# A change to a kernel

A Trainium2 kernel in raw Bass. Each change is traced through the code before it is run; then its result is given, and at the end why.

## The inputs

From the reference program:

~~~python
kernel_name = 'mk_xattn_ffn_d1_seqx_r8_38d9ca'
~~~

The reference program's inputs, by name, type and shape:

~~~text
x: float32 [8, 256, 256]
ctx_2048: float32 [8, 1601, 256]
L0_xattn_W_fc: float32 [256, 256]
L0_xattn_b_fc: float32 [256]
L0_xattn_W_q: float32 [256, 256]
L0_xattn_b_q: float32 [256]
L0_xattn_W_k: float32 [256, 256]
L0_xattn_b_k: float32 [256]
L0_xattn_W_v: float32 [256, 256, 1, 1]
L0_xattn_b_v: float32 [256]
L0_ffn_gate_w: float32 [256, 8]
L0_ffn_base_gate_up: float32 [256, 1024]
L0_ffn_base_down: float32 [512, 256]
L0_ffn_expert_gate_up: float32 [8, 256, 1024]
L0_ffn_expert_down: float32 [8, 512, 256]
~~~

## The kernel

This version passes the check below. Parts that the changes do not touch are left out, as marked.

~~~python
# ... lines 1 to 3 stand in the diff
F32 = mybir.dt.float32
F32R = mybir.dt.float32r
I32 = mybir.dt.int32
U32 = mybir.dt.uint32
ALU = mybir.AluOpType
ACT = mybir.ActivationFunctionType
AX = mybir.AxisListType
P = 128
B = 8
NQ = 256
NK = 1601
D = 256
KC = D // P
H = 16
DH = D // H
PAIRS = H // 2
EPS = 1e-5
QT = NQ // P
KT = -(-NK // P)
GROUPS = 4
GP = PAIRS // GROUPS
GQ = 2 * GP * QT
PHASES = B * GROUPS
VS = DH + 1
GV = 2 * GP * VS
VW = GV + 32 - VS
CHUNKS = [(0, 384, 0), (384, 384, 0), (768, 384, 0), (1151, 450, 1)]
CW = max(w for _, w, _ in CHUNKS)
CP = -(-CW // 8) * 8
# ... lines 33 to 38 stand in the diff
    return min(P, NK - kt * P)
def chunk_tiles(c):
    last = KT if c == len(CHUNKS) - 1 else 3 * c + 3
    return [(kt, kt * P - CHUNKS[c][0], key_rows(kt)) for kt in range(3 * c, last)]
# ... lines 43 to 92 left out
ORDER = [x for step in STEP for x in step]
AHEAD = ORDER[ORDER.index("tm"):].count("S")
def phase_items(steps):
    items, n = [], AHEAD
    for step in steps:
# ... lines 98 to 107 left out
    assert n in (AHEAD, SCORES + AHEAD), n
    return items
ITEMS, LATE_ITEMS, LAST_ITEMS = [phase_items(steps) for steps in (STEP, LATE, LAST)]
def items_in(p):
    return ITEMS if p < LATE_FROM else LATE_ITEMS if p + 1 < PHASES else LAST_ITEMS
# ... lines 113 to 119 stand in the diff
        return p + 6 < PHASES
    if kind in ("p", "v"):
        return p + 5 < PHASES
    if kind in ("S1", "tm"):
# ... lines 124 to 128 left out
    if kind in ("stat", "norm"):
        return b > 0
    if kind in ("out", "prev", "accout"):
        return p > 0
    return True
def items_of(b, g, s):
    p, items = GROUPS * b + g, []
    for at, kind, arg in items_in(p)[s]:
        if at not in (None, g) or not active(b, g, kind):
# ... lines 138 to 141 left out
            items += [("prev", kt) for kt in left_over(p - 1)]
    if (p, s) in EXTRA:
# ... lines 144 to 160 stand in the diff
        self.n, self.later, self.bank = n, later, n % BANKS
    def count(self, value, each):
        return value if self.later is None else value + each * self.later
# ... lines 164 to 183 left out
def before_unit(u):
    return Unit(PRE_AT[u])
# ... lines 186 to 198 stand in the diff
    v_at = nc.dram_tensor("v_at", [B, P, KT, H * VS], F32).ap()
    with ExitStack() as ctx:
        def sb(name, shape, dt):
            return ctx.enter_context(nc.sbuf_tensor(name, shape, dt))
        def sem(name):
            return ctx.enter_context(nc.semaphore(name))
# ... lines 205 to 210 stand in the diff
        prob = t.prob
# ... lines 212 to 214 left out
        mx = sb("mx", [P, 2, GQ, len(RANGES)], F32)
        mxr = sb("mxr", [P, GQ], F32)
        mrow = sb("mrow", [GQ, P], F32R)
        st = [ctx.enter_context(nc.psum_tensor(f"st{i}", [P, 4 * NQ], F32)) for i in range(2)]
        acc = ctx.enter_context(nc.psum_tensor("acc", [P, 512], F32))
        side = [ctx.enter_context(nc.psum_tensor(f"side{i}", [P, 512], F32)) for i in range(BANKS)]
        side_full = sem("side_full")
        side_free = [sem(f"side_free{i}") for i in range(BANKS)]
        raw_in, xin_in = t.raw_in, t.xin_in
        hi_c = sem("hi_c")
        lo_c = sem("lo_c")
        hi_f = sem("hi_f")
        lo_f = sem("lo_f")
# ... lines 228 to 233 stand in the diff
        v_in = [sem(f"v_in{g}") for g in range(GROUPS)]
# ... lines 235 to 245 left out
        xhi_done = sem("xhi_done")
        xlo_done = sem("xlo_done")
# ... lines 248 to 265 left out
        w_in = [sem(f"w_in{i}") for i in range(3)]
# ... lines 267 to 283 stand in the diff
            if known(value):
                eng.wait_ge(s, value)
        def unit_full(eng, u):
            eng.wait_ge(side_full, u.full())
        def unit_out(eng, u):
# ... lines 289 to 294 stand in the diff
            for q in range(QT):
                mm = pe.transpose(side[u.bank][:, q * P:(q + 1) * P], xn[:, q, k * P:(k + 1) * P], t.ident[:, :])
            mm.then_inc(side_full, 1)
        def pe_fc_x(pe, u, b):
            pe.wait_ge(xlo_done, b + 1)
# ... lines 300 to 323 left out
        def pe_half(pe, u, c, m, wi, hi, lo):
            bank_free(pe, u)
            w = CHUNKS[c][1]
            i = 0
            for k in range(KC):
                for wt, mov in ((t.whi, hi), (t.whi, lo), (t.wlo, hi)):
                    mm = pe.matmul(side[u.bank][:, 0:w], wt[:, wi, k, m * P:(m + 1) * P], mov[:, k, 0:w],
                                   start=(i == 0), stop=(i == 3 * KC - 1))
                    i += 1
# ... lines 333 to 345 stand in the diff
                    for a, wt in ((fhi, t.whi), (fhi, t.wlo), (flo, t.whi)):
# ... lines 347 to 349 left out
            mm.then_inc(side_full, 1)
# ... lines 351 to 360 stand in the diff
        def pe_turn_max(pe, u, p):
            pe.wait_ge(mx_done, p + 1)
            bank_free(pe, u)
            pe.transpose(side[u.bank][0:GQ, 0:P], mxr[:, :], t.ident[:, :]).then_inc(side_full, 1)
# ... lines 365 to 414 left out
        def act_turned_rows(act, u, b):
# ... lines 416 to 419 left out
            act.activation(k.xt[:, :, :], turned, ACT.Copy).then_inc(side_free[u.bank], 1)
# ... lines 421 to 424 left out
        def act_gate_high(act):
            act.wait_ge(gate_in, 16)
            act.activation(k.gwh[:, :, :], k.gw[:, :, :], ACT.Copy).then_inc(gate_hi_done, 1)
# ... lines 428 to 431 left out
        def act_exp(act, p, g, s):
# ... lines 433 to 438 stand in the diff
            unit_full(act, u)
            after(act, xlo_done, b)
            act.activation(xr[:, k, :], side[u.bank][:, 0:NQ], ACT.Copy).then_inc(side_free[u.bank], 1)
        def act_high_x(act, u_turn):
            for u in u_turn:
                unit_out(act, u)
            act.activation(xhi[:, :, :], xr[:, :, :], ACT.Copy).then_inc(xhi_done, 1)
        def act_fc_x(act, u):
            unit_full(act, u)
            for m in range(KC):
                op = act.activation(xfc[:, m, :], side[u.bank][:, m * NQ:(m + 1) * NQ], ACT.Relu,
                                    bias=t.bias[:, 0, m:m + 1])
            op.then_inc(side_free[u.bank], 1)
        def act_proj_x(act, u, b):
            unit_full(act, u)
            after(act, q_out, 16 * b)
            for m in range(KC):
                op = act.activation(xparts[:, 0, m, :], side[u.bank][:, m * NQ:(m + 1) * NQ], ACT.Identity,
# ... lines 457 to 486 stand in the diff
                dst = vst[0:rows, 2 * i + j:2 * i + j + k, :].rearrange("p k (h s) -> p k h s", s=VS)
# ... lines 488 to 495 left out
        def dve_statistics(dve, b):
            dve.wait_ge(x1_ready, GROUPS * (b + 1))
# ... lines 498 to 505 left out
        def dve_normalise_rows(dve, b, u_turn):
# ... lines 507 to 509 left out
            for q in range(QT):
                i = QT * b + q
                dve.tensor_scalar(xn[:, q, :], res[:, q, :], k.mv[:, i, 0:1], k.rstd[:, i:i + 1],
                                  ALU.subtract, ALU.mult).then_inc(rows_done, 1)
        def dve_low_last(dve, u):
# ... lines 515 to 522 stand in the diff
                dve.tensor_scalar(xn[:, q, :], xin[:, q, :], mean, rstd, ALU.subtract, ALU.mult).then_inc(xn_done, 1)
# ... lines 524 to 530 left out
        def dve_resid_x(dve, u, b):
            unit_full(dve, u)
            after(dve, res_in, b)
# ... lines 534 to 540 stand in the diff
               .then_inc(side_free[u.bank], 1)
        def dve_score(dve, u, p, n):
            r, hq = divmod(n, GQ)
# ... lines 544 to 550 stand in the diff
                unit_out(dve, u)
            dve.tensor_reduce(mxr[:, :], mx[:, p % 2, :, :], AX.X, ALU.max).then_inc(mx_done, 1)
        def dve_acc_out(dve, p):
            dve.wait_ge(pv_done, KT * (p + 1))
            after(dve, x1_ready, p)
            dve.tensor_copy(accsb[:, :], acc[:, 0:NQ]).then_inc(acc_out, 1)
        def dve_out(dve, u, p, b, g):
            unit_full(dve, u)
            o = side[u.bank][:, 0:NQ].rearrange("p (q j s) -> p q j s", q=QT, s=32)
            dve.reciprocal(rec[:, :, :], o[:, :, :, DH]).then_inc(rec_done, 1)
# ... lines 561 to 566 left out
            r = res[:, :, g * 4 * DH:(g + 1) * 4 * DH]
# ... lines 568 to 573 stand in the diff
        def pool_fc_low(pool, q, c):
            w = CHUNKS[c][1]
# ... lines 576 to 581 stand in the diff
                .then_inc(xlo_done, 1)
# ... lines 583 to 633 left out
        def sp_lent_free(sp):
            b, g = divmod(LENT_FROM - 1, GROUPS)
# ... lines 636 to 670 stand in the diff
            if g == 0:
                sp.wait_ge(q_out, 16 * (b + 1))
            pairs = slice(GP * g, GP * g + GP)
            for i, part in enumerate((0, 0, 1)):
                for j in range(2):
                    r = 16 * j
                    sp.dma_start(t.qst[32 * i + r:32 * i + r + 16, pairs, j * NQ:(j + 1) * NQ].bitcast(F32),
                                 rows_of(q_at, b, part)[r:r + 16, pairs, :]).then_inc(qst_in[g], 16)
        def sp_load_keys(sp, b, g, o, end, s):
            pairs = slice(GP * g, GP * g + GP)
            for i, part in ((1, 1), (0, 0), (2, 0)):
# ... lines 682 to 694 stand in the diff
            sp.dma_start(t.v[:, g, 0:KT - 1, 0:GV], v_at[b][:, 0:KT - 1, cols]).then_inc(v_in[g], 16)
# ... lines 696 to 699 left out
        def sp_store(sp, b):
            sp.wait_ge(x1_ready, GROUPS * (b + 1))
            sp.dma_start(x1[b].rearrange("(t p) d -> p t d", p=P), res[:, :, :]).then_inc(x1_out, 16)
        def behind(b, g, n):
            return (b + (g + n) // GROUPS, (g + n) % GROUPS)
# ... lines 705 to 721 left out
        def rows_unit(b):
            p = [p for (p, s), item in EXTRA.items() if item == ("rows", b)][0]
            at, g = divmod(p, GROUPS)
            return body_unit(at, at, g, "rows", b)
# ... lines 726 to 764 stand in the diff
                        p, last = GROUPS * b + g, GROUPS * at + g
# ... lines 766 to 811 left out
            def _(pool):
                pool.memset(t.ident[:, :], 0.0).then_inc(set_done, 1)
                pool.memset(t.half[:, :], -0.5).then_inc(set_done, 1)
                pool.wait_ge(set_done, 2)
                pool.affine_select(out=t.ident[:, :], in_=t.ident[:, :], compare_op=ALU.not_equal, fill=1.0,
# ... lines 817 to 838 stand in the diff
                        c = behind(b, g, 6)[1]
# ... lines 840 to 843 left out
                        if g == 1 and at > 0:
# ... lines 845 to 850 stand in the diff
                            pool_piece(pool, p - WEIGHTS_FROM)
# ... lines 852 to 868 left out
            def _(act):
                for i, bias in enumerate(t.bias_in):
# ... lines 871 to 877 stand in the diff
                        act_turned_x(act, before_unit((kind, q, arg)), 0, arg)
# ... lines 879 to 882 left out
                    elif kind == "xp":
# ... lines 884 to 905 stand in the diff
                        for s in range(KT):
                            act_exp(act, p, g, s)
                            for kind, arg in items_of(at, g, s):
                                if kind == "xchi":
                                    act_high_x(act, [body_unit(b, at, g, "xturn", k) for k in range(KC)])
                                elif kind == "chi":
# ... lines 912 to 918 stand in the diff
                                    act_fc_x(act, body_unit(b, at, g, kind, arg))
# ... lines 920 to 936 left out
                act_turned_last(act, Unit(AT_END + B))
# ... lines 938 to 967 stand in the diff
                    elif kind == "p":
                        dve_proj(dve, before_unit((kind, q, arg)), q, q % len(CHUNKS), arg)
                    elif kind == "S":
# ... lines 971 to 982 stand in the diff
                                    dve_proj_x(dve, body_unit(b, at, g, kind, arg), b + 1)
# ... lines 984 to 1007 left out
            def _(pe):
                for kind, q, arg in PRE:
# ... lines 1010 to 1019 left out
                    elif kind == "f":
                        if q == 0:
                            pe.wait_ge(w_lo_done, 1)
                        pe_fc(pe, before_unit((kind, q, arg)), q, c, arg)
                    elif kind == "p":
                        if q == 0:
                            pe.wait_ge(w_lo_done, 3)
                        pe_proj(pe, before_unit((kind, q, arg)), q, c, arg)
                    elif kind == "v":
                        pe_val(pe, before_unit((kind, q, arg)), q, c, arg)
# ... lines 1030 to 1044 stand in the diff
                        for s in range(KT):
                            pe_transposed_scores(pe, p, g, s)
                            for kind, arg in items_of(at, g, s):
# ... lines 1048 to 1064 left out
                                    pe_val(pe, body_unit(b, at, g, kind, arg), p + 5, behind(b, g, 5)[1], arg)
                                elif kind in ("S1", "S2"):
# ... lines 1067 to 1073 stand in the diff
                                    pe_out(pe, body_unit(b, at, g, kind, arg), p - 1)
                                elif kind == "rows":
# ... lines 1076 to 1085 left out
E = 8
# ... lines 1087 to 1089 left out
T = N // P
# ... lines 1091 to 1108 left out
ROW = D + 2
# ... lines 1110 to 1129 left out
        def sb(name, shape, dt=F32):
            return ctx.enter_context(nc.sbuf_tensor(name, shape, dt))
        def sem(name):
            return ctx.enter_context(nc.semaphore(name))
# ... lines 1134 to 1154 left out
        below, ones = [ranking[:, 2 + i, 0:P] for i in range(2)]
# ... lines 1156 to 1170 left out
        tiles = [sb(f"tiles{i}", [P, E]) for i in range(2)]
# ... lines 1172 to 1183 left out
        py = [bank(f"py{i}") for i in range(4)]
# ... lines 1185 to 1224 left out
        def after(eng, s, value):
            if value > 0:
                eng.wait_ge(s, value)
# ... lines 1228 to 1242 left out
        def shared_sum(eng, c, some=range(TQ)):
# ... lines 1244 to 1636 left out
def attend(nc, t, k, x, ctx_t, w_fc, b_fc, w_q, b_q, w_k, b_k, w_v, b_v, x1, rows_at, gate_w, gate_up, down, w_at,
           slot_x, acc):
    with ExitStack() as ctx:
        def sb(name, shape, dt):
            return ctx.enter_context(nc.sbuf_tensor(name, shape, dt))
        t.kst = sb("kst", [P, PAIRS, NK], F32R)
        t.qst = sb("qst", [P, PAIRS, 2 * NQ], F32R)
        t.v = sb("v", [P, GROUPS, KT, VW], F32)
        t.prob = sb("prob", [P, KT, 4 * NQ], F32)
        t.bias = sb("bias", [P, 3, KC], F32)
        t.bias_in = [b_fc, b_q, b_k]
        t.bv = sb("bv", [P, D], F32)
        t.ident = k.ident
        t.stats = sb("stats", [P, B * QT, 6], F32)
# ... lines 1651 to 1662 stand in the diff
        attention(nc, t, k, x, ctx_t, x1, rows_at, gate_w, gate_up, down, w_at, slot_x, acc)
def program(nc, x, ctx_t, w_fc, b_fc, w_q, b_q, w_k, b_k, w_v, b_v, gate_w, gate_up, down, out):
# ... lines 1665 to 1670 left out
        def sb(name, shape, dt=F32):
            return ctx.enter_context(nc.sbuf_tensor(name, shape, dt))
        k.ident = sb("ident", [P, P])
        k.mv = sb("mv", [P, T, 2])
        k.rstd = sb("rstd", [P, T])
# ... lines 1676 to 1711 left out
        with nc.sbuf_tensor("lent", [P, taken], F32):
# ... lines 1713 to 1738 left out
~~~

## The check

Each version is built for the chip and then run in the instruction-level simulator with its race detector on. The run must end, and the outputs must be finite and agree with the reference within bounds. A version can fail by a data race, a semaphore race, a deadlock, NaN or inf, wrong values, a read of memory that it has not written, or a refusal by the build. The simulator fills memory that was never written with NaN and refuses most reads of bytes that still belong to an earlier tile. The race detector takes semaphore waits and drains, with what follows from them, as order. Queue order serves between TensorE's matmuls and transposes, except in the row-tile case below; on another engine it does not order a compute instruction's write after an earlier compute instruction's read, whatever the distance. It also counts as data races, when nothing orders them, two engines on one PSUM bank and 32-partition quadrant, reads included; two matmuls from different row tiles of one tiling mode into one bank and quadrant; and two Pool instructions in which different Q7 cores both read or both write the same 16 partitions, the cores being counted from each operand's start partition. A wait on an engine's compute instruction covers its earlier compute instructions. Most reads of SBUF or PSUM bytes last written under another tensor's name are refused, padding included.

## Change 1, to the kernel above

~~~diff
--- before.py
+++ after.py
@@ -1,3 +1,4 @@
+import math
 from contextlib import ExitStack
 import concourse.bass as bass
 from concourse import mybir
@@ -33,6 +34,7 @@
 CT = 4
 VALUE_STORES = 2 * len(CHUNKS) + 1
 RANGES = [(0, 402), (402, 400), (802, 400), (NK - 400, 400)]
+FIRST_RANGES = [(0, 384), (384, 384), (768, 384), (1151, 450)]
 SCORES = len(RANGES) * GQ
 BANKS = 3
 def key_rows(kt):
@@ -113,7 +115,7 @@
 def left_over(p):
     done = [arg for step in items_in(p) for _, kind, arg in step if kind == "V"]
     return range(len(done), KT)
-NO_BANK = ("chi", "fhi", "xchi", "V", "prev", "accout", "stat", "norm")
+NO_BANK = ("chi", "fhi", "xchi", "V", "prev", "accout", "stat", "norm", "w")
 def active(b, g, kind):
     p = GROUPS * b + g
     if kind in ("f", "chi", "fhi"):
@@ -144,17 +146,21 @@
         at = ([kind in ("V", "prev") for kind, _ in items] + [True]).index(True)
         items.insert(at, EXTRA[p, s])
     return items
-PRE = [("chi", 0, 0), ("f", 0, 0), ("f", 0, 1), ("xturn", 0, 0), ("xturn", 0, 1), ("xchi", 0, 0), ("chi", 1, 0),
-       ("fhi", 0, 0), ("xfc", 0, 0), ("f", 1, 0), ("f", 1, 1), ("chi", 2, 0), ("xp", 0, 0),
-       ("p", 0, 0), ("p", 0, 1), ("v", 0, 0), ("v", 0, 1), ("fhi", 1, 0), ("xres", 0, 0),
-       ("f", 2, 0), ("f", 2, 1), ("chi", 3, 0), ("p", 1, 0), ("p", 1, 1), ("v", 1, 0), ("v", 1, 1), ("fhi", 2, 0),
-       ("f", 3, 0), ("f", 3, 1), ("chi", 4, 0), ("p", 2, 0), ("p", 2, 1), ("v", 2, 0), ("v", 2, 1), ("fhi", 3, 0)]
-PRE += [("f", 4, 0), ("S", 0, 0), ("f", 4, 1), ("chi", 5, 0), ("S", 0, 1), ("p", 3, 0), ("S", 0, 2), ("p", 3, 1),
-        ("S", 0, 3), ("v", 3, 0), ("S", 0, 4), ("v", 3, 1), ("fhi", 4, 0), ("S", 0, 5), ("S", 0, 6), ("S", 0, 7)]
-PRE += [("f", 5, 0), ("S", 0, 8), ("f", 5, 1), ("S", 0, 9), ("p", 4, 0), ("S", 0, 10), ("p", 4, 1), ("S", 0, 11),
-        ("v", 4, 0), ("S", 0, 12), ("v", 4, 1), ("fhi", 5, 0), ("S", 0, 13), ("S", 0, 14), ("S", 0, 15)]
-PRE += [("S", 1, n) for n in range(AHEAD - 3)] + [("S", 0, n) for n in range(2 * GQ, SCORES)]
-PRE += [("S", 1, AHEAD - 3), ("S", 1, AHEAD - 2), ("tm", 0, 0), ("S", 1, AHEAD - 1)]
+PRE = [("chi", 0, 0), ("w", 0, 0), ("f", 0, 0), ("chi", 1, 0), ("f", 0, 1), ("xturn", 0, 0), ("xturn", 0, 1),
+       ("xchi", 0, 0), ("fhi", 0, 0), ("f", 1, 0), ("w", 0, 1), ("xfc", 0, 0), ("f", 1, 1), ("w", 0, 2),
+       ("xp", 0, 0), ("chi", 2, 0), ("fhi", 1, 0),
+       ("p", 0, 0), ("p", 0, 1), ("v", 0, 0), ("v", 0, 1), ("xres", 0, 0), ("f", 2, 0), ("f", 2, 1), ("chi", 3, 0),
+       ("p", 1, 0), ("p", 1, 1), ("fhi", 2, 0), ("v", 1, 0), ("v", 1, 1),
+       ("f", 3, 0), ("S", 0, 0), ("S", 0, 1), ("f", 3, 1), ("S", 0, 2), ("S", 0, 3), ("chi", 4, 0),
+       ("p", 2, 0), ("S", 0, 4), ("S", 0, 5), ("p", 2, 1), ("S", 0, 6), ("S", 0, 7), ("fhi", 3, 0),
+       ("v", 2, 0), ("S", 0, 8), ("S", 0, 9), ("v", 2, 1), ("S", 0, 10), ("S", 0, 11),
+       ("p", 3, 0), ("S", 0, 12), ("S", 0, 13), ("p", 3, 1), ("S", 0, 14), ("S", 0, 15),
+       ("f", 4, 0), ("S", 0, 16), ("S", 0, 17), ("f", 4, 1), ("S", 0, 18), ("S", 0, 19), ("chi", 5, 0),
+       ("v", 3, 0), ("S", 0, 20), ("S", 0, 21), ("fhi", 4, 0), ("v", 3, 1), ("S", 0, 22), ("S", 0, 23),
+       ("p", 4, 0), ("S", 0, 24), ("S", 0, 25), ("p", 4, 1), ("S", 0, 26), ("S", 0, 27),
+       ("f", 5, 0), ("S", 0, 28), ("S", 0, 29), ("f", 5, 1), ("S", 0, 30), ("S", 0, 31),
+       ("v", 4, 0), ("tm", 0, 0), ("v", 4, 1), ("S", 1, 0), ("S", 1, 1), ("fhi", 5, 0)]
+PRE += [("S", 1, n) for n in range(2, AHEAD)]
 FIRST_CHUNKS = 5
 class Unit:
     def __init__(self, n, later=None):
@@ -186,13 +192,17 @@
 def body_unit(b, at, g, kind, arg):
     n = BODY_AT[at, g, kind, arg]
     return Unit(n) if isinstance(b, int) else Unit(n, b - at)
-def layer_statistics(dve, t, k, x, count, a, b):
-    for i in range(a, b):
-        op = dve.bn_stats(t.stats[:, i, :], x[:, i - a, :])
-        count(op, i == b - 1)
-    for i in range(a, b):
-        op = dve.bn_aggr(k.mv[:, i, :], t.stats[:, i, :])
-        count(op, i == b - 1)
+def ranges_of(p):
+    return FIRST_RANGES if p == 0 else RANGES
+def second(q):
+    return q < FIRST_CHUNKS and q % 2 == 0
+def second_input(q):
+    return q <= FIRST_CHUNKS and q % 2 == 1
+def chunks_ahead(q):
+    others = len([i for i in range(q) if second(i)])
+    return q - others, others
+def value_stores(q, other):
+    return sum(3 if i % len(CHUNKS) == len(CHUNKS) - 1 else 2 for i in range(q) if second(i) == other)
 def attention(nc, t, k, x, ctx_t, x1, rows_at, gate_w, gate_up, down, w_at, slot_x, sums):
     parts_at = nc.dram_tensor("parts_at", [B, 2, D, NK], F32).ap()
     q_at = nc.dram_tensor("q_at", [B, 2, D, NQ], F32).ap()
@@ -205,6 +215,16 @@
         raw, chi, clo, fc, fhi, flo, parts = t.raw, t.chi, t.clo, t.fc, t.fhi, t.flo, t.parts
         xin, vst, xr, xhi, xlo, xfc, xparts = t.xin, t.vst, t.xr, t.xhi, t.xlo, t.xfc, t.xparts
         piece, piece_hi = t.piece, t.piece_hi
+        def raw_of(q):
+            return t.raws[q - 1] if 0 < q < FIRST_CHUNKS else raw
+        def inputs_of(q):
+            return (t.chi2, t.clo2) if second_input(q) else (chi, clo)
+        def layer_of(q):
+            return (t.fc2, t.fhi2, t.flo2) if second(q) else (fc, fhi, flo)
+        def parts_of(q):
+            return t.parts2 if second(q) else parts
+        def vst_of(q):
+            return t.vst2 if second(q) else vst
         xn = sb("xn", [P, QT, D], F32)
         resx = sb("resx", [P, QT, D], F32)
         res = sb("res", [P, QT, D], F32)
@@ -228,6 +248,10 @@
         phi_done = sem("phi_done")
         parts_out = sem("parts_out")
         v_out = sem("v_out")
+        parts2_out = sem("parts2_out")
+        v2_out = sem("v2_out")
+        raws_in = [sem(f"raws_in{i}") for i in range(1, FIRST_CHUNKS)]
+        next_in = [sem(f"next_in{i}") for i in range(2)]
         first_in = [sem(f"first_in{c}") for c in range(len(CHUNKS))]
         kst_in = [sem(f"kst_in{g}") for g in range(GROUPS)]
         qst_in = [sem(f"qst_in{g}") for g in range(GROUPS)]
@@ -267,17 +291,13 @@
         small_in = sem("small_in")
         w_hi_done = sem("w_hi_done")
         w_lo_done = sem("w_lo_done")
-        first_stats = sem("first_stats")
-        first_var = sem("first_var")
-        first_rstd = sem("first_rstd")
+        x_stats = sem("x_stats")
+        x_rstd = sem("x_rstd")
         set_done = sem("set_done")
         zero_done = sem("zero_done")
         ones_done = sem("ones_done")
         ones_in = sem("ones_in")
         empty_done = sem("empty_done")
-        rest_stats = sem("rest_stats")
-        rest_var = sem("rest_var")
-        rest_rstd = sem("rest_rstd")
         def known(value):
             return not (isinstance(value, int) and value <= 0)
         def after(eng, s, value):
@@ -289,6 +309,10 @@
             eng.wait_ge(side_free[u.bank], u.out())
         def bank_free(eng, u):
             after(eng, side_free[u.bank], u.free())
+        def parts_stored(eng, q):
+            here, others = chunks_ahead(q)
+            after(eng, parts_out, 32 * here)
+            after(eng, parts2_out, 32 * others)
         def pe_turn_x(pe, u, b, k):
             pe.wait_ge(xn_done, QT * b + QT)
             bank_free(pe, u)
@@ -333,13 +357,14 @@
             mm.then_inc(side_full, 1)
         def pe_fc(pe, u, q, c, m):
             pe.wait_ge(lo_c, q + 1)
-            pe_half(pe, u, c, m, 0, chi, clo)
+            pe_half(pe, u, c, m, 0, *inputs_of(q))
         def pe_proj(pe, u, q, c, m):
             pe.wait_ge(lo_f, q + 1)
-            pe_half(pe, u, c, m, 1, fhi, flo)
+            pe_half(pe, u, c, m, 1, *layer_of(q)[1:])
         def pe_val(pe, u, q, c, i):
             pe.wait_ge(lo_f, q + 1)
             bank_free(pe, u)
+            _, fhi, flo = layer_of(q)
             for j, (_, o, rows) in enumerate(chunk_tiles(c)[2 * i:2 * i + 2]):
                 n = 0
                 for k in range(KC):
@@ -351,10 +376,11 @@
         def pe_stack_in(pe, b, g):
             pe.wait_ge(kst_in[g], 48 * (b if g < 2 else b + 1))
             pe.wait_ge(qst_in[g], 96 * (b + 1))
-        def pe_score(pe, u, g, n):
+        def pe_score(pe, u, p, n):
             bank_free(pe, u)
             r, hq = divmod(n, GQ)
-            o, w = RANGES[r]
+            o, w = ranges_of(p)[r]
+            g = p % GROUPS
             pair, col = GP * g + hq // 4, hq % 4
             pe.matmul(side[u.bank][:, 0:w], t.qst[0:96, pair, col * P:(col + 1) * P], t.kst[0:96, pair, o:o + w],
                       start=True, stop=True).then_inc(side_full, 1)
@@ -433,6 +459,16 @@
             rows = key_rows(s)
             act.wait_ge(st_full, KT * p + s + 1)
             after(act, pv_done, KT * (p - 1) + s + 1)
+            if p == 0:
+                if s == 0:
+                    act.wait_ge(lo_c, FIRST_CHUNKS)
+                    act.wait_ge(w_lo_done, 3)
+                if s == t.lent_layer // (4 * NQ):
+                    act.wait_ge(lo_f, FIRST_CHUNKS)
+                if s == t.lent_values // (4 * NQ):
+                    act.wait_ge(v2_out, 16 * value_stores(FIRST_CHUNKS, True))
+                if s == t.lent_parts // (4 * NQ):
+                    act.wait_ge(parts2_out, 32 * chunks_ahead(FIRST_CHUNKS)[1])
             act.activation(prob[0:rows, s, :], st[(KT * g + s) % 2][0:rows, :], ACT.Exp,
                            scale=float(DH) ** -0.5).then_inc(exp_done, 1)
         def act_turned_x(act, u, b, k):
@@ -457,30 +493,44 @@
                                     bias=t.bias[:, 1, m:m + 1])
             op.then_inc(xphi_done, 1)
         def act_chunk_high(act, q, c):
-            w = CHUNKS[c][1]
-            act.wait_ge(raw_in, 16 * (q + 1))
-            act.activation(chi[:, :, 0:w], raw[:, :, 0:w], ACT.Copy).then_inc(hi_c, 1)
+            w, to = CHUNKS[c][1], inputs_of(q)[0]
+            if 0 < q < FIRST_CHUNKS:
+                act.wait_ge(raws_in[q - 1], 16)
+            else:
+                act.wait_ge(raw_in, 16 * (q - FIRST_CHUNKS + 2 if q else 1))
+            if 2 <= q <= FIRST_CHUNKS:
+                unit_full(act, before_unit(("f", q - 2, 1)))
+            act.activation(to[:, :, 0:w], raw_of(q)[:, :, 0:w], ACT.Copy).then_inc(hi_c, 1)
         def act_fc(act, u, q, c, m):
-            w = CHUNKS[c][1]
+            w, fc = CHUNKS[c][1], layer_of(q)[0]
             unit_full(act, u)
-            after(act, lo_f, q)
+            after(act, lo_f, q - 1 if q <= FIRST_CHUNKS else q)
             act.activation(fc[:, m, 0:w], side[u.bank][:, 0:w], ACT.Relu, bias=t.bias[:, 0, m:m + 1])\
                .then_inc(side_free[u.bank], 1)
-        def act_fc_high(act, u_fc, c):
+        def act_fc_high(act, u_fc, q, c):
             w = CHUNKS[c][1]
+            fc, fhi, _ = layer_of(q)
             for u in u_fc:
                 unit_out(act, u)
+            if 2 <= q <= FIRST_CHUNKS:
+                unit_full(act, before_unit(("v", q - 2, 1)))
             act.activation(fhi[:, :, 0:w], fc[:, :, 0:w], ACT.Copy).then_inc(hi_f, 1)
         def act_proj(act, u, q, c, m):
             w = CHUNKS[c][1]
             unit_full(act, u)
-            after(act, parts_out, 32 * q)
-            act.activation(parts[:, 0, m, 0:w], side[u.bank][:, 0:w], ACT.Identity, bias=t.bias[:, 2, m:m + 1])\
+            if second(q):
+                after(act, parts2_out, 32 * chunks_ahead(q)[1])
+            else:
+                after(act, parts_out, 32 * chunks_ahead(q)[0])
+            if m == 0 and 2 <= q <= FIRST_CHUNKS:
+                act.wait_ge(first_in[q - 2], 96)
+            act.activation(parts_of(q)[:, 0, m, 0:w], side[u.bank][:, 0:w], ACT.Identity, bias=t.bias[:, 2, m:m + 1])\
                .then_inc(phi_done, 1)
         def act_val(act, u, b, c, i):
-            tiles = chunk_tiles(c)[2 * i:2 * i + 2]
+            tiles, q = chunk_tiles(c)[2 * i:2 * i + 2], len(CHUNKS) * b + c
+            vst = vst_of(q)
             unit_full(act, u)
-            after(act, v_out, 16 * (VALUE_STORES * b + 2 * c))
+            after(act, v2_out if second(q) else v_out, 16 * value_stores(q, second(q)))
             same = len(tiles) == 2 and tiles[1][2] == P
             for j, k in [(0, 2)] if same else [(j, 1) for j in range(len(tiles))]:
                 rows = tiles[j][2]
@@ -515,8 +565,31 @@
             dve.wait_ge(last_hi, 1)
             dve.tensor_tensor(k.xl[:, :, N - NQ:N], side[u.bank][:, :].rearrange("p (c n) -> p c n", c=KC),
                               k.xh[:, :, N - NQ:N].bitcast(F32), ALU.subtract).then_inc(side_free[u.bank], 1)
+        def dve_statistics_x(dve, b):
+            dve.wait_ge(xin_in, 16 * (b + 1))
+            for q in range(QT):
+                dve.bn_stats(t.stats[:, QT + q, :], xin[:, q, :]).then_inc(x_stats, 1)
+            dve.wait_ge(x_stats, 5 * b + QT)
+            for q in range(QT):
+                dve.bn_aggr(k.mv[:, QT * b + q, :], t.stats[:, QT + q, :]).then_inc(x_stats, 1)
+            dve.wait_ge(x_stats, 5 * b + 2 * QT)
+            dve.tensor_scalar(t.vare[:, QT * b:QT * (b + 1)], k.mv[:, QT * b:QT * (b + 1), 1], EPS, None, ALU.add)\
+               .then_inc(x_stats, 1)
+        def dve_low_x(dve):
+            dve.wait_ge(xhi_done, 1)
+            dve.tensor_tensor(xlo[:, :, :], xr[:, :, :], xhi[:, :, :].bitcast(F32), ALU.subtract).then_inc(xlo_done, 1)
+        def dve_fc_low(dve, q, c):
+            w = CHUNKS[c][1]
+            fc, fhi, flo = layer_of(q)
+            dve.wait_ge(hi_f, q + 1)
+            dve.tensor_tensor(flo[:, :, 0:w], fc[:, :, 0:w], fhi[:, :, 0:w].bitcast(F32), ALU.subtract)\
+               .then_inc(lo_f, 1)
+        def dve_weight_low(dve, i):
+            dve.wait_ge(w_hi_done, i + 1)
+            dve.tensor_tensor(t.wlo[:, i, :, :], t.wraw[:, i, :, :], t.whi[:, i, :, :].bitcast(F32),
+                              ALU.subtract).then_inc(w_lo_done, 1)
         def dve_normalise_x(dve, b):
-            dve.wait_ge(xin_in, 16 * (b + 1))
+            dve.wait_ge(x_rstd, b + 1)
             after(dve, rows_out, 16 * (b - 2))
             for q in range(QT):
                 mean, rstd = k.mv[:, bass.ds(QT * b + q, 1), 0], k.rstd[:, bass.ds(QT * b + q, 1)]
@@ -534,7 +607,7 @@
             dve.tensor_tensor(resx[:, :, :], side[u.bank][:, :].rearrange("p (q d) -> p q d", q=QT), xin[:, :, :],
                               ALU.add).then_inc(side_free[u.bank], 1)
         def dve_proj(dve, u, q, c, m):
-            w = CHUNKS[c][1]
+            w, parts = CHUNKS[c][1], parts_of(q)
             dve.wait_ge(phi_done, KC * q + m + 1)
             dve.scalar_tensor_tensor(parts[:, 1, m, 0:w], in0=side[u.bank][:, 0:w], scalar=t.bias[:, 2, m:m + 1],
                                      in1=parts[:, 0, m, 0:w].bitcast(F32), op0=ALU.add, op1=ALU.subtract)\
@@ -544,7 +617,7 @@
             if n == 0:
                 after(dve, mx_done, p - 1)
             unit_full(dve, u)
-            dve.tensor_reduce(mx[:, p % 2, hq, r:r + 1], side[u.bank][:, 0:RANGES[r][1]], AX.X, ALU.max)\
+            dve.tensor_reduce(mx[:, p % 2, hq, r:r + 1], side[u.bank][:, 0:ranges_of(p)[r][1]], AX.X, ALU.max)\
                .then_inc(side_free[u.bank], 1)
         def dve_max(dve, u_last, p):
             for u in u_last:
@@ -568,6 +641,7 @@
             dve.tensor_tensor(r, r, att.rearrange("p q j s -> p q (j s)"), ALU.add).then_inc(x1_ready, 1)
         def pool_chunk_low(pool, q, c):
             w = CHUNKS[c][1]
+            raw, (chi, clo) = raw_of(q), inputs_of(q)
             pool.wait_ge(hi_c, q + 1)
             pool.tensor_tensor(clo[:, :, 0:w], raw[:, :, 0:w], chi[:, :, 0:w].bitcast(F32), ALU.subtract)\
                 .then_inc(lo_c, 1)
@@ -576,6 +650,10 @@
             pool.wait_ge(hi_f, q + 1)
             pool.tensor_tensor(flo[:, :, 0:w], fc[:, :, 0:w], fhi[:, :, 0:w].bitcast(F32), ALU.subtract)\
                 .then_inc(lo_f, 1)
+        def pool_rstd_x(pool, b):
+            pool.wait_ge(x_stats, 5 * (b + 1))
+            q = slice(QT * b, QT * (b + 1))
+            pool.tensor_tensor(k.rstd[:, q], t.vare[:, q], t.half[:, q], ALU.pow).then_inc(x_rstd, 1)
         def pool_low_x(pool, b):
             pool.wait_ge(xhi_done, b + 1)
             pool.tensor_tensor(xlo[:, :, :], xr[:, :, :], xhi[:, :, :].bitcast(F32), ALU.subtract)\
@@ -636,35 +714,48 @@
             unit_full(sp, body_unit(b, b, g, "S1", SCORES - 1))
             sp.wait_ge(exp_done, KT * (LENT_FROM - 1) + 8)
             sp.wait_ge(mx_done, LENT_FROM + 1)
-            sp.wait_ge(parts_out, 32 * PHASES)
-            sp.wait_ge(v_out, 16 * VALUE_STORES * B)
+            parts_stored(sp, PHASES)
+            values_stored(sp, PHASES)
             sp.wait_ge(q_out, 16 * B)
         def sp_load_shared(sp, a):
             load_part(sp, k.wb, w_at, E, a, shared_in)
         def sp_load_x(sp, b, u_resid):
             unit_out(sp, u_resid)
             sp.dma_start(xin[:, :, :], x[b].rearrange("(t p) d -> p t d", p=P)).then_inc(xin_in, 16)
+        def values_stored(eng, q):
+            after(eng, v_out, 16 * value_stores(q, False))
+            after(eng, v2_out, 16 * value_stores(q, True))
         def sp_load_chunk(sp, q, b, c):
             o, w, _ = CHUNKS[c]
-            sp.wait_ge(lo_c, q)
-            sp.dma_start(raw[:, :, 0:w], ctx_t[b].rearrange("(k p) n -> p k n", p=P)[:, :, o:o + w])\
-              .then_inc(raw_in, 16)
+            if q >= FIRST_CHUNKS:
+                sp.wait_ge(lo_c, 1 if q == FIRST_CHUNKS else q)
+            sp.dma_start(raw_of(q)[:, :, 0:w], ctx_t[b].rearrange("(k p) n -> p k n", p=P)[:, :, o:o + w])\
+              .then_inc(raws_in[q - 1] if 0 < q < FIRST_CHUNKS else raw_in, 16)
         def sp_store_keys(sp, u, b, c, m):
             o, w, lead = CHUNKS[c]
+            q = len(CHUNKS) * b + c
             unit_out(sp, u)
             sp.dma_start(parts_at[b][:, m * P:(m + 1) * P, o + lead:o + w].rearrange("q p n -> p q n"),
-                         parts[:, :, m, lead:w].bitcast(F32)).then_inc(parts_out, 16)
+                         parts_of(q)[:, :, m, lead:w].bitcast(F32)).then_inc(parts2_out if second(q) else parts_out, 16)
+        def sp_first_keys(sp, u, c):
+            o, w, lead = CHUNKS[c]
+            unit_out(sp, u)
+            for i, part in ((1, 1), (0, 0), (2, 0)):
+                for a in range(GP):
+                    sp.dma_start(t.kst[32 * i:32 * i + 32, a, o + lead:o + w],
+                                 parts_of(c)[32 * a:32 * a + 32, part, 0, lead:w]).then_inc(first_in[c], 16)
         def sp_store_queries(sp, u, b):
             unit_out(sp, u)
             sp.dma_start(q_at[b].rearrange("q (k p) n -> p (q k) n", p=P),
                          xparts[:, :, :, :].rearrange("p q k n -> p (q k) n").bitcast(F32)).then_inc(q_out, 16)
         def sp_store_values(sp, u_val, b, c):
-            tiles = chunk_tiles(c)
+            tiles, q = chunk_tiles(c), len(CHUNKS) * b + c
+            vst, out = vst_of(q), v2_out if second(q) else v_out
             unit_out(sp, u_val[0])
-            sp.dma_start(v_at[b][:, tiles[0][0]:tiles[0][0] + 2, :], vst[:, 0:2, :]).then_inc(v_out, 16)
+            sp.dma_start(v_at[b][:, tiles[0][0]:tiles[0][0] + 2, :], vst[:, 0:2, :]).then_inc(out, 16)
             unit_out(sp, u_val[1])
             for i, (kt, _, rows) in enumerate(tiles[2:]):
-                sp.dma_start(v_at[b][0:rows, kt, :], vst[0:rows, 2 + i, :]).then_inc(v_out, 16)
+                sp.dma_start(v_at[b][0:rows, kt, :], vst[0:rows, 2 + i, :]).then_inc(out, 16)
         def rows_of(at, b, part):
             return at[b][part].rearrange("(a r) n -> r a n", r=32)
         def sp_load_queries(sp, b, g):
@@ -682,13 +773,13 @@
                 sp.dma_start(t.kst[32 * i:32 * i + 32, pairs, o:end].bitcast(F32),
                              rows_of(parts_at, b, part)[:, pairs, o:end]).then_inc(s, 16)
         def sp_load_group(sp, b, g):
-            if g == 0:
-                sp.wait_ge(parts_out, 32 * len(CHUNKS) * (b + 1))
+            if g == 0 or (b, g) == (0, 2):
+                parts_stored(sp, len(CHUNKS) * (b + 1))
             sp_load_keys(sp, b, g, 0, NK, kst_in[g])
             sp_load_queries(sp, b, g)
         def sp_load_values(sp, b, g):
             if g == 0:
-                sp.wait_ge(v_out, 16 * VALUE_STORES * (b + 1))
+                values_stored(sp, len(CHUNKS) * (b + 1))
             cols = slice(GV * g, GV * (g + 1))
             rows = key_rows(KT - 1)
             sp.dma_start(t.v[0:rows, g, KT - 1, 0:GV], v_at[b][0:rows, KT - 1, cols]).then_inc(v_in[g], 16)
@@ -726,39 +817,44 @@
         with nc.Block() as block:
             @block.sync
             def _(sp):
-                tokens = x.rearrange("b (t p) d -> p (b t) d", p=P)
                 w = CHUNKS[0][1]
                 sp.dma_start(raw[:, :, 0:w], ctx_t[0].rearrange("(k p) n -> p k n", p=P)[:, :, 0:w]).then_inc(raw_in, 16)
                 for i in range(3):
                     sp.dma_start(t.wraw[:, i, :, :], t.weights[i].rearrange("(c p) n -> p c n", p=P))\
                       .then_inc(w_in[i], 16)
                     if i == 0:
-                        sp.dma_start(xin[:, :, :], tokens[:, 0:QT, :]).then_inc(xin_in, 16)
+                        sp.dma_start(xin[:, :, :], x[0].rearrange("(t p) d -> p t d", p=P)).then_inc(xin_in, 16)
+                        sp_load_chunk(sp, 1, 0, 1)
+                sp.dma_start(t.wq[:, :, :], t.w_q.rearrange("(c p) n -> p c n", p=P)).then_inc(small_in, 16)
+                for q in range(2, FIRST_CHUNKS):
+                    sp_load_chunk(sp, q, *divmod(q, len(CHUNKS)))
                 sp.wait_ge(ones_done, 1)
-                sp.dma_start(t.kst[96:97, :, :].rearrange("p a n -> p (a n)").bitcast(F32), t.ones).then_inc(ones_in, 16)
-                sp_load_chunk(sp, 1, 0, 1)
-                sp.dma_start(t.xrest[:, :, :], tokens[:, QT:, :]).then_inc(t.x_rest_in, 16)
-                sp_load_chunk(sp, 2, 0, 2)
+                sp.dma_start(t.kst[96:97, 1:, :], t.kst[96:97, 0:1, :].broadcast_to([1, PAIRS - 1, NK]))\
+                  .then_inc(ones_in, 16)
+                sp_load_chunk(sp, FIRST_CHUNKS, *divmod(FIRST_CHUNKS, len(CHUNKS)))
                 sp_store_queries(sp, before_unit(("xp", 0, 0)), 0)
                 sp.wait_ge(zero_done, 1)
-                sp.wait_ge(set_done, 5)
+                sp.wait_ge(set_done, 6)
                 for q in range(FIRST_CHUNKS):
                     b, c = divmod(q, len(CHUNKS))
+                    if b == 0:
+                        sp_first_keys(sp, before_unit(("p", q, 0)), c)
                     for m in range(KC):
                         sp_store_keys(sp, before_unit(("p", q, m)), b, c, m)
+                    if q == 0:
+                        sp_load_queries(sp, 0, 0)
                     sp_store_values(sp, [before_unit(("v", q, i)) for i in range(2)], b, c)
-                    if q + 3 < FIRST_CHUNKS + 2:
-                        sp_load_chunk(sp, q + 3, *divmod(q + 3, len(CHUNKS)))
-                    if b == 0:
-                        o, w, lead = CHUNKS[c]
-                        sp.wait_ge(parts_out, 32 * (q + 1))
-                        for g in range(2):
-                            sp_load_keys(sp, 0, g, o + lead, o + w, first_in[c])
-                    if q in (0, 2):
-                        sp_load_queries(sp, 0, q // 2)
-                    if c == len(CHUNKS) - 1:
+                    if q == 1:
+                        sp_load_x(sp, 1, before_unit(("xres", 0, 0)))
+                        sp_load_queries(sp, 0, 1)
+                    if q == 2:
+                        parts_stored(sp, 2)
+                        sp_load_keys(sp, 0, 1, 0, 768, next_in[0])
+                    if q == 3:
+                        parts_stored(sp, 4)
+                        sp_load_keys(sp, 0, 1, 768, NK, next_in[1])
                         sp_load_values(sp, 0, 0)
-                sp_load_x(sp, 1, before_unit(("xres", 0, 0)))
+                        sp_load_chunk(sp, FIRST_CHUNKS + 1, *divmod(FIRST_CHUNKS + 1, len(CHUNKS)))
                 sp_max_row(sp, before_unit(("tm", 0, 0)), 0)
                 def body(b, at):
                     for g in range(GROUPS):
@@ -817,22 +913,17 @@
                                    base=0, pattern=[[-1, P]], channel_multiplier=1).then_inc(set_done, 1)
                 pool.memset(vst[:, :, :].rearrange("p k (h s) -> p k h s", s=VS)[:, :, :, DH:VS], 1.0)\
                     .then_inc(set_done, 1)
+                pool.memset(t.vst2[:, :, :].rearrange("p k (h s) -> p k h s", s=VS)[:, :, :, DH:VS], 1.0)\
+                    .then_inc(set_done, 1)
                 pool.memset(t.v[:, :, :, GV:VW], 1.0).then_inc(set_done, 1)
                 pool.memset(t.empty[:, 0:D + 1], 0.0).then_inc(empty_done, 1)
                 pool.iota(t.empty[:, D + 1:D + 2].bitcast(U32), [[1, 1]], base=N, channel_multiplier=1)\
                     .then_inc(empty_done, 1)
                 pool_chunk_low(pool, 0, 0)
-                pool.wait_ge(first_var, 1)
-                pool.tensor_tensor(k.rstd[:, 0:QT], t.vare[:, 0:QT], t.half[:, 0:QT], ALU.pow).then_inc(first_rstd, 1)
-                pool_low_x(pool, 0)
-                for q in range(FIRST_CHUNKS + 1):
-                    if q < FIRST_CHUNKS:
-                        pool_chunk_low(pool, q + 1, (q + 1) % len(CHUNKS))
-                    pool_fc_low(pool, q, q % len(CHUNKS))
-                    if q == 1:
-                        pool.wait_ge(rest_var, 1)
-                        pool.tensor_tensor(k.rstd[:, QT:], t.vare[:, QT:], t.half[:, QT:], ALU.pow)\
-                            .then_inc(rest_rstd, 1)
+                pool_rstd_x(pool, 0)
+                for q in range(1, FIRST_CHUNKS + 1):
+                    pool_chunk_low(pool, q, q % len(CHUNKS))
+                pool_rstd_x(pool, 1)
                 def body(b, at):
                     for g in range(GROUPS):
                         p = GROUPS * b + g
@@ -845,6 +936,8 @@
                             pool_residual(pool, b, resid_unit(b, at))
                         if g == 0 and at + 1 < B:
                             pool_low_x(pool, b + 1)
+                        if g == 3 and at + 2 < B:
+                            pool_rstd_x(pool, b + 2)
                         if active(at, g, "fhi"):
                             pool_fc_low(pool, p + 6, c)
                         if 0 <= p - WEIGHTS_FROM < WEIGHT_PIECES:
@@ -871,7 +964,6 @@
                     act.dma_start(t.bias[:, i, :], bias.rearrange("(c p) -> p c", p=P),
                                   allow_slow_non_contiguous=True).then_inc(small_in, 16)
                 act.dma_start(t.bv[:, :], t.b_v.partition_broadcast(P)).then_inc(small_in, 16)
-                act.dma_start(t.wq[:, :, :], t.w_q.rearrange("(c p) n -> p c n", p=P)).then_inc(small_in, 16)
                 for kind, q, arg in PRE:
                     b, c = divmod(q, len(CHUNKS))
                     if kind == "xturn":
@@ -884,22 +976,21 @@
                         act_proj_x(act, before_unit((kind, q, arg)), 0)
                     elif kind == "chi":
                         act_chunk_high(act, q, c)
-                        if q == 0:
-                            for i in range(3):
-                                act.wait_ge(w_in[i], 16)
-                                act.activation(t.whi[:, i, :, :], t.wraw[:, i, :, :], ACT.Copy).then_inc(w_hi_done, 1)
+                    elif kind == "w":
+                        act.wait_ge(w_in[arg], 16)
+                        act.activation(t.whi[:, arg, :, :], t.wraw[:, arg, :, :], ACT.Copy).then_inc(w_hi_done, 1)
+                        if arg == 0:
                             act.wait_ge(small_in, 16 * (len(t.bias_in) + 2))
                     elif kind == "f":
                         act_fc(act, before_unit((kind, q, arg)), q, c, arg)
                     elif kind == "fhi":
-                        act_fc_high(act, [before_unit(("f", q, m)) for m in range(KC)], c)
+                        act_fc_high(act, [before_unit(("f", q, m)) for m in range(KC)], q, c)
                     elif kind == "p":
                         act_proj(act, before_unit((kind, q, arg)), q, c, arg)
                     elif kind == "v":
                         act_val(act, before_unit((kind, q, arg)), b, c, arg)
                     elif kind == "tm":
                         act_max_row(act, before_unit((kind, q, arg)), 0)
-                act.wait_ge(rest_var, 1)
                 def body(b, at):
                     for g in range(GROUPS):
                         p = GROUPS * b + g
@@ -912,7 +1003,7 @@
                                     act_chunk_high(act, p + 6, behind(b, g, 6)[1])
                                 elif kind == "fhi":
                                     act_fc_high(act, [body_unit(b, at, g, "f", m) for m in range(KC)],
-                                                behind(b, g, 6)[1])
+                                                p + 6, behind(b, g, 6)[1])
                                 elif kind == "xturn":
                                     act_turned_x(act, body_unit(b, at, g, kind, arg), b + 1, arg)
                                 elif kind == "xfc":
@@ -938,30 +1029,19 @@
                 act_gate(act, Unit(AT_END + B + 1), B - 1)
             @block.vector
             def _(dve):
-                dve.memset(t.ones, 1.0).then_inc(ones_done, 1)
+                dve.memset(t.kst[96:97, 0, :].bitcast(F32), 1.0).then_inc(ones_done, 1)
                 dve.memset(t.qst[0:96, :, :].bitcast(F32), 0.0).then_inc(zero_done, 1)
-                def count(s):
-                    done = [0]
-                    def step(op, wait):
-                        done[0] += 1
-                        op.then_inc(s, 1)
-                        if wait:
-                            dve.wait_ge(s, done[0])
-                    return step
-                dve.wait_ge(xin_in, 16)
-                layer_statistics(dve, t, k, xin, count(first_stats), 0, QT)
-                dve.tensor_scalar(t.vare[:, 0:QT], k.mv[:, 0:QT, 1], EPS, None, ALU.add).then_inc(first_var, 1)
-                for i in range(3):
-                    dve.wait_ge(w_hi_done, i + 1)
-                    dve.tensor_tensor(t.wlo[:, i, :, :], t.wraw[:, i, :, :], t.whi[:, i, :, :].bitcast(F32),
-                                      ALU.subtract).then_inc(w_lo_done, 1)
-                dve.wait_ge(first_rstd, 1)
+                dve_weight_low(dve, 0)
+                dve_statistics_x(dve, 0)
                 dve_normalise_x(dve, 0)
-                dve.wait_ge(t.x_rest_in, 16)
-                layer_statistics(dve, t, k, t.xrest, count(rest_stats), QT, B * QT)
-                dve.tensor_scalar(t.vare[:, QT:], k.mv[:, QT:, 1], EPS, None, ALU.add).then_inc(rest_var, 1)
                 for kind, q, arg in PRE:
-                    if kind == "xp":
+                    if kind == "xchi":
+                        dve_low_x(dve)
+                    elif kind == "fhi":
+                        dve_fc_low(dve, q, q % len(CHUNKS))
+                    elif kind == "w" and arg > 0:
+                        dve_weight_low(dve, arg)
+                    elif kind == "xp":
                         dve_proj_x(dve, before_unit((kind, q, arg)), 0)
                     elif kind == "xres":
                         dve_resid_x(dve, before_unit((kind, q, arg)), 0)
@@ -971,12 +1051,14 @@
                         dve_score(dve, before_unit((kind, q, arg)), q, arg)
                         if arg == SCORES - 1:
                             dve_max(dve, pre_scores(0), 0)
-                dve.wait_ge(rest_rstd, 1)
+                            dve_statistics_x(dve, 1)
                 def body(b, at):
                     for g in range(GROUPS):
                         p = GROUPS * b + g
                         if g == 0 and at + 1 < B:
                             dve_normalise_x(dve, b + 1)
+                        if g == 3 and at + 2 < B:
+                            dve_statistics_x(dve, b + 2)
                         for s in range(KT):
                             for kind, arg in items_of(at, g, s):
                                 if kind == "xp":
@@ -1030,15 +1112,15 @@
                     elif kind == "S":
                         if arg == 0:
                             pe.wait_ge(qst_in[q], 96)
-                        if q == 0 and arg == 0:
-                            pe.wait_ge(first_in[0], 96)
-                        if q == 0 and arg % GQ == 0 and arg // GQ + 1 < len(CHUNKS):
-                            pe.wait_ge(first_in[arg // GQ + 1], 96)
+                        if q == 0 and arg % GQ == 0:
+                            pe.wait_ge(first_in[arg // GQ], 96)
+                        if q == 1 and arg == 0:
+                            pe.wait_ge(next_in[0], 48)
                         pe_score(pe, before_unit((kind, q, arg)), q, arg)
                     elif kind == "tm":
                         pe_turn_max(pe, before_unit((kind, q, arg)), 0)
                 pe.wait_ge(ones_in, 16)
-                pe.wait_ge(set_done, 5)
+                pe.wait_ge(set_done, 6)
                 def body(b, at):
                     for g in range(GROUPS):
                         p = GROUPS * b + g
@@ -1067,7 +1149,9 @@
                                     ahead = behind(b, g, 1 if kind == "S1" else 2)
                                     if kind == "S2" and arg == 0:
                                         pe_stack_in(pe, *ahead)
-                                    pe_score(pe, body_unit(b, at, g, kind, arg), ahead[1], arg)
+                                    if p == 0 and arg == AHEAD:
+                                        pe.wait_ge(next_in[1], 48)
+                                    pe_score(pe, body_unit(b, at, g, kind, arg), p + int(kind[1]), arg)
                                 elif kind == "tm":
                                     pe_turn_max(pe, body_unit(b, at, g, kind, arg), p + 1)
                                 elif kind == "out":
@@ -1651,12 +1735,22 @@
         t.vare = sb("vare", [P, B * QT], F32)
         t.half = sb("half", [P, B * QT], F32)
         t.empty = sb("empty", [P, ROW], F32)
-        lent = t.prob[:, :, :].rearrange("p k n -> p (k n)")
-        o = (B - 1) * QT * D
-        t.xrest = lent[:, 0:o].rearrange("p (t d) -> p t d", d=D)
-        t.wraw = lent[:, o:o + 3 * KC * D].rearrange("p (i k n) -> p i k n", i=3, k=KC)
-        t.ones = lent[0:PAIRS, o + 3 * KC * D:o + 3 * KC * D + NK]
-        t.x_rest_in = ctx.enter_context(nc.semaphore("x_rest_in"))
+        lent, at = t.prob[:, :, :].rearrange("p k n -> p (k n)"), [0]
+        def borrow(pattern, dt=F32, **sizes):
+            n = math.prod(sizes.values())
+            o, at[0] = at[0], at[0] + n
+            assert at[0] <= KT * 4 * NQ, at
+            return (lent if dt == F32 else lent.bitcast(dt))[:, o:o + n].rearrange(pattern, **sizes)
+        t.wraw = borrow("p (i k n) -> p i k n", i=3, k=KC, n=D)
+        t.raws = [borrow("p (k n) -> p k n", k=KC, n=CP) for _ in range(1, FIRST_CHUNKS)]
+        t.chi2, t.clo2 = [borrow("p (k n) -> p k n", F32R, k=KC, n=CP) for _ in range(2)]
+        t.lent_layer = at[0]
+        t.fc2 = borrow("p (k n) -> p k n", k=KC, n=CP)
+        t.fhi2, t.flo2 = [borrow("p (k n) -> p k n", F32R, k=KC, n=CP) for _ in range(2)]
+        t.lent_values = at[0]
+        t.vst2 = borrow("p (k n) -> p k n", k=CT, n=H * VS)
+        t.lent_parts = at[0]
+        t.parts2 = borrow("p (q k n) -> p q k n", F32R, q=2, k=KC, n=CP)
         t.raw_in = ctx.enter_context(nc.semaphore("raw_in"))
         t.xin_in = ctx.enter_context(nc.semaphore("xin_in"))
         t.weights, t.w_q, t.b_v = [w_fc, w_k, w_v], w_q, b_v
~~~

### Trace

Step 1. Hunks, in order.
- `import math`, `FIRST_RANGES`, and "w" in `NO_BANK`.
- `PRE` is reordered: scores move earlier and weight splits become items.
- `layer_statistics` goes. `ranges_of`, `second`, `second_input`, `chunks_ahead` and `value_stores` come.
- `raw_of`, `inputs_of`, `layer_of`, `parts_of` and `vst_of` pick second buffers. New semaphores are `parts2_out`, `v2_out`, `raws_in`, `next_in`, `x_stats` and `x_rstd`.
- PE helpers take buffers by q, and `pe_score` takes p.
- `act_exp` gains waits at p == 0. Act chunk, layer, projection and value helpers gain or alter waits.
- DVE gains per-batch statistics, `dve_low_x`, `dve_fc_low` and `dve_weight_low`. Pool gains `pool_rstd_x`.
- SP: `parts_stored`, `values_stored`, `sp_first_keys`, new prologue loads, and row 96 of `kst` copied by a broadcast DMA.
- `set_done` goes from 5 to 6 for the `vst2` memset.
- `borrow` carves the second buffers out of `prob`.

Step 2. Borrowed space, in fp32 per partition. `wraw` takes 0–1536, four raws reach 5184, and `chi2, clo2` reach 7008. `fc2, fhi2, flo2` reach 9744, `vst2` takes 4*16*17 = 1088 to 10832, and `parts2` takes 1824 to 12656. The limit is 13*1024 = 13312, so the assertion holds.

Step 3. Does `act_exp` at p = 0 overwrite live bytes? Slot 0 waits `lo_c` 5 and `w_lo_done` 3, which covers `wraw` and the raws. Chunk 5 also uses `chi2`/`clo2` (slots 5 and 6), beyond `lo_c` 5. Act has run `act_fc` for ("f", 5, 1) in PRE, whose `unit_full` follows PE's last read. Slot 6 waits `lo_f` 5. Slot 9 waits `v2_out` 16*6 = 96; chunks 0, 2 and 4 store twice each, six DMAs. Slot 10 waits `parts2_out` 96, three chunks of 32. The `sp_first_keys` reads of `parts2` (chunks 0 and 2) are covered by `act.wait_ge(first_in[q - 2], 96)` at q = 2 and 4. These agree.

Step 4. Double-buffer reuse. At q = 2, `chi` waits for unit ("f", 0, 1); at q = 5, `chi2` waits for ("f", 3, 1). `fc` at q waits `lo_f` q - 1, the low part of q - 2, which itself follows Act's own high copy. At q = 6 the main `fc` was last used by q = 5, and the wait is `lo_f` 6. `fhi` waits for ("v", q - 2, 1), which stands earlier in PRE each time. `parts` at q = 3 waits `parts_out` 32*1, the store of chunk 1; q = 5 waits 64 and `first_in[3]`. Each reuse has a wait.

Step 5. Load counts. `raw_in` is 16 for q = 0, 32 for q = 5 and 48 for q = 6. The q = 6 load waits `lo_c` 6, so one load is in flight at a time. `small_in` still totals 3 + 1 + 1 = 5 DMAs, 80. `first_in[c]` gets 3 parts * 2 pairs = 6 DMAs, 96; `next_in` gets 3 each, 48. The counts match.

Step 6. Statistics. Per batch `x_stats` rises 2 + 2 + 1 = 5, with waits at 5b + 2, 5b + 4 and 5(b + 1). The next `bn_stats` rewrites rows `QT + q` after the wait at 5b + 4, so the aggregate reads are done. The body wait at g == 3 for batch b + 2 depends on where SP issues `sp_load_x`; those lines are left out, so nothing is concluded there.

Step 7. Early PRE order. Act runs chi 0, w 0, f 0 0, chi 1, f 0 1, xturn, xchi. DVE does weight low 0, then statistics, then normalises. Pool does chunk low 0, then `pool_rstd_x(0)`, then chunk low 1. PE's unit 4 (f 1 0) uses bank 1, freed by unit 1. p 0 0 needs `w_lo_done` 3; DVE reaches w 1 and w 2 before xp. No cycle shows.

Step 8. Key ranges. Score range 0 for p = 0 is columns 0–383, range 3 is 1151–1600. Chunk 3 starts at 1151 and its first column is skipped through lead 1, but chunk 2 wrote up to column 1151, and `first_in[2]` was waited for by then. Every column read is written.

Step 9. Are the operands of the new DMAs legal? `t.kst = sb("kst", [P, PAIRS, NK], F32R)`, and `parts2` is borrowed as F32R. The earlier key load writes `t.kst[...].bitcast(F32)` from an F32 DRAM tensor. The removed ones load also had `.bitcast(F32)` on `kst`. The query load bitcasts `t.qst` likewise.

`sp_first_keys` issues `sp.dma_start(t.kst[32 * i:32 * i + 32, a, o + lead:o + w], parts_of(c)[...])` with no bitcast. The new ones copy issues `sp.dma_start(t.kst[96:97, 1:, :], t.kst[96:97, 0:1, :].broadcast_to(...))`, also with none. Both destinations are float32r.

Could equal dtypes on both sides save it? The Trainium skill's page "DMA: Bandwidth & Descriptors" says a float32r source is taken as float32, so a float32r destination is a cast whatever the source. It says that casting belongs to the GpSimd-issued software path alone, and that this is enforced at build time. Both DMAs are issued from SP, the hardware path. Nothing in the printed lines turns the destination into F32. The first such instruction is the ones copy near the start of the sync block.

Step 10. Remaining places. The memset of `kst[96:97, 0, :]` by DVE is bitcast to F32 and starts at partition 96, a quadrant start. The ones copy waits `ones_done`, and its row 0 is read while rows 1 to 7 are written, so the ranges are disjoint. `set_done` counts 2 + 1 + 1 + 1 + 1 = 6, as waited for.

Step 11. Weighing. The waits and counts traced in steps 3 to 8 hold, and the unseen `sp_load_x` position leaves only an open possibility of a stall. The float32r destinations on SP DMAs are unconditional and met while the kernel is built, ahead of any simulation. The forecast is that the build refuses the kernel at the broadcast copy into row 96 of `kst`, with `sp_first_keys` carrying the same fault.

Verdict before the run: the build refuses it (chance of passing: 9 in 100).

### Result

The version was refused by the build.

~~~text
ValueError: only gpsimd can initiate dmas that cast (dtypes that differ, or float32r to float32r), but attempted to cast in_=AP(tensor=SBTensorHandle(name='kst', shape=VecI64([128, 8, 1601]), dtype=dt.float32r, base_partition=0, manual_sbuf_range=None, manual_base_name=None, donated_from=None), offset=1229568, ap=[[12808, 1], [0, 7], [1, 1601]], const_val=None, runtime_checks=(), dep_tracking_offset=None) to out=AP(tensor=SBTensorHandle(name='kst', shape=VecI64([128, 8, 1601]), dtype=dt.float32r, base_partition=0, manual_sbuf_range=None, manual_base_name=None, donated_from=None), offset=1231169, ap=[[12808, 1], [1601, 7], [1, 1601]], const_val=None, runtime_checks=(), dep_tracking_offset=None)
  line 1807, in program: attend(nc, t, k, x, ctx_t, w_fc, b_fc, w_q, b_q, w_k, b_k, w_v, b_v, x1, rows_at, gate_w, gate_up, down,
  line 1757, in attend: attention(nc, t, k, x, ctx_t, x1, rows_at, gate_w, gate_up, down, w_at, slot_x, acc)
  line 818, in attention: @block.sync
  line 832, in _: sp.dma_start(t.kst[96:97, 1:, :], t.kst[96:97, 0:1, :].broadcast_to([1, PAIRS - 1, NK]))\
~~~

## Trying a fix

Step 9 found this fault. The message names `kst` float32r as both `in_` and `out`; offsets 1229568 and 1231169 are rows 0 and 1 of partition 96 in the SP broadcast copy. Both sides need F32 views, there and in `sp_first_keys`, which repeats the slip.

~~~diff
--- before.py
+++ after.py
@@ -743,6 +743,7 @@
             for i, part in ((1, 1), (0, 0), (2, 0)):
                 for a in range(GP):
-                    sp.dma_start(t.kst[32 * i:32 * i + 32, a, o + lead:o + w],
-                                 parts_of(c)[32 * a:32 * a + 32, part, 0, lead:w]).then_inc(first_in[c], 16)
+                    sp.dma_start(t.kst[32 * i:32 * i + 32, a, o + lead:o + w].bitcast(F32),
+                                 parts_of(c)[32 * a:32 * a + 32, part, 0, lead:w].bitcast(F32))\
+                      .then_inc(first_in[c], 16)
         def sp_store_queries(sp, u, b):
             unit_out(sp, u)
@@ -830,5 +831,6 @@
                     sp_load_chunk(sp, q, *divmod(q, len(CHUNKS)))
                 sp.wait_ge(ones_done, 1)
-                sp.dma_start(t.kst[96:97, 1:, :], t.kst[96:97, 0:1, :].broadcast_to([1, PAIRS - 1, NK]))\
+                sp.dma_start(t.kst[96:97, 1:, :].bitcast(F32),
+                             t.kst[96:97, 0:1, :].bitcast(F32).broadcast_to([1, PAIRS - 1, NK]))\
                   .then_inc(ones_in, 16)
                 sp_load_chunk(sp, FIRST_CHUNKS, *divmod(FIRST_CHUNKS, len(CHUNKS)))
~~~

With F32 on both sides the two SP transfers are plain copies of the same bytes, so the dtype refusal goes. The bitcast stands before the broadcast, on a slice of unit step. No count or address changes. The refusal came before any simulation, so a second fault may show: the statistics wait at `g == 3` rests on left-out load positions, and the reordered `PRE` has never run. A pass is somewhat likelier than not. Chance of passing: 60 in 100.

The patched version was refused by the build.

~~~text
DOES NOT COMPILE: [INTERNAL_ERROR] [NCC_INLA001] Unhandled exception with message: === BIR verification failed ===
Reason: Instruction output is consumed by FP32r matmult I-6634 but is not rounded to FP32r
Instruction: I-53
Opcode: DMACopy
Instruction Source: (DMACopy: I-53)Source Kernel "kernel:"File "kernel.py",line 824
Output index: 0
Argument AP:
Access Pattern: [[13312,128],[256,2],[1,256]]
Offset: 0
Memory Location: {prob}@SB<0,164512>(128x53248)#Internal DebugInfo: <prob||[128, 13, 1024]>
[cut]
~~~

### A second try, on top of the first

The dtype refusal is gone, and a build fault that it hid now shows. I-53 is the DMA that fills `t.wraw` at offset 0 of `prob`, a tensor declared F32. An FP32r matmul, I-6634, reads `prob` too: `borrow` of change 1 put `chi2`, `clo2`, `fhi2` and `flo2` there, which `pe_half` and `pe_val` read. Their columns start at 5184, clear of `wraw`, so the check evidently goes by the whole tensor. F32 DMAs into the F32R tensor `kst` were accepted before the change. The repair moves those four to pairs 4 to 7 of `kst`: 4 * 912 = 3648 of 6404 columns. The ones copy, which writes row 96 of those pairs, and the group loads behind it must follow PE's last read, unit ("v", 4, 1). Retyping `prob` would leave its F32 Exp writes in doubt.

~~~diff
--- before.py
+++ after.py
@@ -830,8 +830,4 @@
                 for q in range(2, FIRST_CHUNKS):
                     sp_load_chunk(sp, q, *divmod(q, len(CHUNKS)))
-                sp.wait_ge(ones_done, 1)
-                sp.dma_start(t.kst[96:97, 1:, :].bitcast(F32),
-                             t.kst[96:97, 0:1, :].bitcast(F32).broadcast_to([1, PAIRS - 1, NK]))\
-                  .then_inc(ones_in, 16)
                 sp_load_chunk(sp, FIRST_CHUNKS, *divmod(FIRST_CHUNKS, len(CHUNKS)))
                 sp_store_queries(sp, before_unit(("xp", 0, 0)), 0)
@@ -859,4 +855,9 @@
                         sp_load_chunk(sp, FIRST_CHUNKS + 1, *divmod(FIRST_CHUNKS + 1, len(CHUNKS)))
                 sp_max_row(sp, before_unit(("tm", 0, 0)), 0)
+                unit_full(sp, before_unit(("v", FIRST_CHUNKS - 1, 1)))
+                sp.wait_ge(ones_done, 1)
+                sp.dma_start(t.kst[96:97, 1:, :].bitcast(F32),
+                             t.kst[96:97, 0:1, :].bitcast(F32).broadcast_to([1, PAIRS - 1, NK]))\
+                  .then_inc(ones_in, 16)
                 def body(b, at):
                     for g in range(GROUPS):
@@ -1746,8 +1747,11 @@
         t.wraw = borrow("p (i k n) -> p i k n", i=3, k=KC, n=D)
         t.raws = [borrow("p (k n) -> p k n", k=KC, n=CP) for _ in range(1, FIRST_CHUNKS)]
-        t.chi2, t.clo2 = [borrow("p (k n) -> p k n", F32R, k=KC, n=CP) for _ in range(2)]
+        key_room = t.kst[:, :, :].rearrange("p a n -> p (a n)")
+        room_at = 2 * GP * NK
+        t.chi2, t.clo2, t.fhi2, t.flo2 = [
+            key_room[:, room_at + i * KC * CP:room_at + (i + 1) * KC * CP].rearrange("p (k n) -> p k n", k=KC)
+            for i in range(4)]
         t.lent_layer = at[0]
         t.fc2 = borrow("p (k n) -> p k n", k=KC, n=CP)
-        t.fhi2, t.flo2 = [borrow("p (k n) -> p k n", F32R, k=KC, n=CP) for _ in range(2)]
         t.lent_values = at[0]
         t.vst2 = borrow("p (k n) -> p k n", k=CT, n=H * VS)
~~~

No printed FP32r matmul reads `prob` any more. The `unit_full` wait covers the reads of ("f", 5, 1) and ("v", 4, 1), and through `lo_c` and `lo_f` those of Pool and DVE, before row 96 and groups 2 and 3 are written. PE needs `ones_in` only after `PRE`, so no cycle appears. `prob` uses 9008 of 13312 columns. Left-out load positions and another build rule, or a fault in the first simulation, remain the risk. Chance of passing: 57 in 100.

The patched version passed the check.

The run confirms that the build accepts both bitcasts and the move of the four buffers to `kst`, and that the added order causes no deadlock or race; the patched version was not run on a chip. The patch cures both refusals for the check. The move changes where the four buffers lie and not how they are written or rounded, so it meets the build's rule; no run showed a wrong value from their old place. It gives up the early place of the ones copy, which now waits for ("v", 4, 1). That the build judges whole tensors stays an inference, and no hunk of the last try was tested alone. That the loads of groups 2 and 3 follow the new wait rests on left-out lines.

## Why change 1 failed

Only a DMA issued from GpSimd may cast, and float32r to float32r counts as a cast. The build's message says so, and the Trainium skill's page "DMA: Bandwidth & Descriptors" agrees. Before the change, `.bitcast(F32)` on `kst` made these loads plain float32 copies.

The first try's run showed a second rule: the build can refuse a DMA whose output counts as consumed by an FP32r matmul and is not rounded to FP32r. The refused DMA fills `wraw`, whose columns no FP32r matmul reads. It shared the F32 tensor `prob` with `chi2`, `clo2`, `fhi2` and `flo2`, which such matmuls do read, so the build evidently judges the tensor and not the columns. Before the change those operands stood in `chi`, `clo`, `fhi` and `flo`, outside the borrowed space. `kst` is declared F32R, and F32 views of it were already written by DMA in the passing kernel.

On a chip. The build refuses this version, so no program exists and nothing reaches a chip.

The trace in hindsight. The forecast was right, and step 9 decided it: it set the missing bitcasts against the float32r rule and picked the first instruction met. The second instance that it named, `sp_first_keys`, was never reached by the build; the patched version bitcasts both of its sides.

The trace did not ask whether float32r views carved from the F32 tensor `prob` would be accepted. Step 2 checked only that they fit, and the first try's run showed that the build refuses the F32 DMA that fills `wraw` when FP32r matmuls read such views of the same tensor.

Step 6 left the place of `sp_load_x` open on left-out lines. The first refusal settled neither that nor the waits of steps 3 to 8. The patched version was simulated and passed, with that place unchanged, so no stall arises from it there.

To carry over. When a change adds or rewrites a DMA that touches a float32r tensor and is not issued from GpSimd, check that it is not a cast: a float32r destination makes it one even when the source is float32r too, while F32 views of both sides make a plain copy. When it carves float32r matmul operands out of a shared tensor, check also how that tensor is declared and what else writes it.
